# Deformable cross-attention, a diagonal state-space scan, then a sparse expert layer

A Trainium2 kernel in raw Bass, and a series of changes to it. Each change is traced through the code, then its result is given.

Instructions are collected in five queues, one per engine; each marked instruction adds one to its queue's semaphore, and a wait names a mark, which stands for a count of that semaphore, or a load. Attention samples keys and values into PSUM through hat weights and gathers them in `acc`, 64 blocks of 320 columns over 128 partitions. For the scores, 32 steps `w` of four matmuls sum each group of 32 partitions through a sliding window of `zsel` into bank 0, partition `32 * r + w`; `join` then moves value rows over key rows that have been used, and a softmax over five points is spread back by `bsel`. The output projection, a scan along time and a routed layer of 16 experts follow, 15 of them under run-time conditions with registers counting their semaphores.

## The inputs

The reference program's inputs, by name, type and shape:

~~~text
x: float32 [8, 64, 512]
ctx_1024: float32 [8, 1601, 512]
mask_BxS2_if0: int32 [8, 1601]
L0_xattn_Wk: float32 [512, 512]
L0_xattn_bk: float32 [512]
L0_xattn_Wv: float32 [512, 512]
L0_xattn_bv: float32 [512]
L0_xattn_Wq: float32 [512, 512]
L0_xattn_bq: float32 [512]
L0_xattn_Woff: float32 [80, 512]
L0_xattn_boff: float32 [80]
L0_xattn_Wo: float32 [512, 512]
L0_xattn_bo: float32 [512]
L0_attn_log_A: float32 [512]
L0_attn_W_B: float32 [512, 512]
L0_attn_b_B: float32 [512]
L0_attn_W_C: float32 [512, 512]
L0_attn_b_C: float32 [512]
L0_attn_W_D: float32 [512, 512]
L0_attn_b_D: float32 [512]
L0_attn_log_dt: float32 [1]
L0_ffn_router_weight: float32 [16, 512]
L0_ffn_router_bias: float32 [16]
L0_ffn_w_gate: float32 [16, 256, 512]
L0_ffn_w_up: float32 [16, 256, 512]
L0_ffn_w_down: float32 [16, 512, 256]
~~~

## The kernel

This version passes the check below. Parts that the changes do not touch are left out, as marked.

~~~python
from contextlib import ExitStack
import numpy as np
import concourse.bass as bass
from concourse import mybir
P = 128
B, S, D, M = 8, 64, 512, 1601
T = B * S
NT = T // P
KC = D // P
H, NK = 16, 5
HD = D // H
NB = 13
DEAD = 32
E, I = 16, 256
EPS = 1e-5
MAGIC = 12582912.0
ALU = mybir.AluOpType
ACT = mybir.ActivationFunctionType
AX = mybir.AxisListType
F32 = mybir.dt.float32
F16 = mybir.dt.float16
I32 = mybir.dt.int32
C_BOFF, C_REF, C_BQ, C_BB, C_LOGA, C_DT, C_VLD, C_NEGP, C_N = 0, 2, 4, 8, 12, 16, 17, 18, 19
INPUTS = [
    ("x", (T, D), F32), ("ctx", (NB, P, B, KC, P), F32), ("mask", (P, B, 13), I32),
    ("wkv", (P, KC, 2 * D), F32), ("bkv", (1, 2 * D), F32), ("wq", (P, KC, D), F32),
    ("woff", (P, KC, 2, 104), F32), ("cols", (P, C_N), F32), ("loc", (1, T), F32),
    ("sel", (104, 40), F16), ("zsel", (P, 63), F32), ("bsel", (P, 32, P), F16),
    ("ident", (P, P), F32), ("vld", (NB, P, 1), F32), ("wo", (P, 4, D), F32),
    ("rows", (3, D), F32), ("wb", (P, KC, D), F32), ("wc", (P, KC, D), F32),
    ("wd", (P, KC, D), F32), ("rw", (P, KC, E), F32), ("rb", (1, E), F32),
    ("low", (1, 16 + 256), F32), ("ltri", (P, P), F32), ("iota", (1, T), F16),
    ("tokc", (P, 5), F32), ("wgu", (E, P, KC, 2 * I), F32), ("wdn", (E, P, 2, D), F32),
]
class Queue:
    def __init__(self, sem):
        self.sem, self.n, self.at, self.items, self.last = sem, 0, {}, [], None
    def do(self, fn, mark=None, wait=()):
        if mark:
            self.n += 1
            self.at[mark] = self.n
            self.last = mark
        self.items.append((fn, mark, wait))
def emit(q, eng, queues, dsem):
    seen = {}
    for fn, mark, wait in q.items:
        for w in wait:
            who, what = w.split(".", 1)
            sem, value = (dsem[what], 16) if who == "d" else (queues[who].sem, queues[who].at[what])
            if seen.get((who, what) if who == "d" else who, 0) < value:
                seen[(who, what) if who == "d" else who] = value
                eng.wait_ge(sem, value)
        ins = fn()
        if mark:
            ins.then_inc(q.sem, 1)
def program(nc, io, out):
    with ExitStack() as ctx:
        def sb(name, shape, dt=F32):
            return ctx.enter_context(nc.sbuf_tensor(name, shape, dt))
        def sem(name):
            return ctx.enter_context(nc.semaphore(name))
        acc_r = sb("acc_r", [P, 20480])
        kv_r = sb("kv_r", [P, 8192])
        wkv_r = sb("wkv_r", [P, 4096])
        ctx_r = sb("ctx_r", [P, 4096])
        qm_r = sb("qm_r", [P, 4096])
        w_r = sb("w_r", [P, 5120])
        ix = sb("ix", [104, 2 * T])
        rp = sb("rp", [104, 2 * T], F16)
        bkv = sb("bkv", [P, 2 * D])
        sel = sb("sel", [104, 40], F16)
        cols = sb("cols", [P, C_N])
        ident = sb("ident", [P, P])
        mk = sb("mk", [P, B, 13], I32)
        ones = sb("ones", [P, P])
        zsel = sb("zsel", [P, 63])
        st6 = sb("st6", [P, NT, 6])
        st2 = sb("st2", [P, NT, 2])
        rstd = sb("rstd", [P, NT])
        small = sb("small", [P, 64])
        flagi = sb("flagi", [1, 1], I32)
        vcol = sb("vcol", [P, 1])
        tmpg = sb("tmpg", [P, 320])
        rbt = sb("rbt", [P, E])
        lowt = sb("lowt", [P, 272])
        comb = sb("comb", [P, NT, E])
        tokc = sb("tokc", [P, 5])
        cnt = sb("cnt", [1, E], I32)
        slot_rows = sb("slot_rows", [P, (E - 1) * NT], I32)
        psum = ctx.enter_context(nc.psum_tensor("psum", [P, 8, 512], F32))
        def bank(i):
            return psum[:, i, :]
        acc = acc_r[:, :].rearrange("p (u c) -> p u c", c=320)
        kv = kv_r[:, :].rearrange("p (b e) -> p b e", b=B)
        wkv = wkv_r[:, :].rearrange("p (k e) -> p k e", k=KC)
        ctxt = ctx_r[:, :].rearrange("p (b k m) -> p b k m", b=B, k=KC)
        qm = qm_r[:, :].rearrange("p (t n) -> p t n", t=8)
        hat = w_r[:, :].rearrange("p (s r n) -> p s r n", s=2, r=10)
        def part(base, off, n):
            return base[:, off:off + n]
        def tile4(base, off):
            return part(base, off, 2048).rearrange("p (k n) -> p k n", k=4)
        xa, xna, xta, wq, qpt = (tile4(acc_r, 2048 * i) for i in range(5))
        woff = part(acc_r, 10240, KC * 208).rearrange("p (k g c) -> p k g c", k=KC, g=2)
        pos = [acc_r[0:104, 11264 + 1024 * i:12288 + 1024 * i] for i in range(4)]
        loct = acc_r[0:104, 15360:15872]
        bsel = kv_r[:, 0:2048].bitcast(F16).rearrange("p (u c) -> p u c", c=P)
        wo = kv_r[:, 2048:4096].rearrange("p (t n) -> p t n", t=4)
        sc = w_r[:, 0:320]
        ex = w_r[:, 320:640]
        mn = w_r[:, 640:704]
        sm = w_r[:, 704:768]
        rc = w_r[:, 768:832]
        at_hi = w_r[:, 1024:1184].bitcast(F16)
        at_lo = w_r[:, 1184:1344].bitcast(F16)
        ctxp = wkv_r[:, 0:2048].rearrange("p (t n) -> p t n", t=4)
        xr = tile4(ctx_r, 0)
        rowt = ctx_r[:, 2048:2048 + 3 * D].rearrange("p (r n) -> p r n", r=3)
        wb, wc = tile4(qm_r, 0), tile4(qm_r, 2048)
        wd = tile4(w_r, 2048)
        xn2, xt2, bu, coef, xs, xn3, xt3 = (tile4(acc_r, 2048 * i) for i in range(7))
        abar = small[:, 0:4]
        dtc = small[:, 4:5]
        rw = w_r[:, 0:KC * E].rearrange("p (k e) -> p k e", k=KC)
        xh = acc_r[:, 0:1024].bitcast(F16).rearrange("p (m d) -> p m d", m=NT)
        xl = acc_r[:, 1024:2048].bitcast(F16).rearrange("p (m d) -> p m d", m=NT)
        iota = acc_r[:, 2048:2304].bitcast(F16)
        picks = [acc_r[:, 2304 + 256 * i:2560 + 256 * i].bitcast(F16).rearrange("p (m s) -> p m s", m=NT)
                 for i in range(4)]
        xg = acc_r[:, 3328:3840]
        ltri = acc_r[:, 3840:3968]
        silu0 = acc_r[:, 8192:9216]
        hid0 = acc_r[:, 9216:10240].rearrange("p (i n) -> p i n", i=2)
        ys = [acc_r[:, 8192 + 512 * i:8704 + 512 * i] for i in range(10)]
        silu = w_r[:, 512:768]
        hid = w_r[:, 768:1024]
        hidt = w_r[:, 1024:1280]
        rh = w_r[:, 1280:1408].bitcast(F16).rearrange("p (m e c) -> p m e c", m=NT, e=E)
        posm = w_r[:, 1408:1472]
        selc = w_r[:, 1472:1552].rearrange("p (m e) -> p m e", m=5)
        lst = w_r[:, 1552:1556]
        pad = w_r[:, 1556:1557]
        wcol = w_r[:, 1557:1558]
        NW = 4
        wbufs = [kv_r[:, 0:3072], kv_r[:, 3072:6144], acc_r[:, 14336:17408], acc_r[:, 17408:20480]]
        rt = [acc_r[:, 4096 + 1024 * i:5120 + 1024 * i] for i in range(4)]
        Q = {k: Queue(sem("s_" + k)) for k in "vapsg"}
        V, A, PE, SP, GP = Q["v"], Q["a"], Q["p"], Q["s"], Q["g"]
# ... lines 149 to 151 left out
        def load(name, dst, src, wait=()):
            dsem[name] = sem("d_" + name)
            SP.do(lambda: sp.dma_start(dst, src).then_inc(dsem[name], 16), wait=wait)
        auto = [0]
        def v(fn, mark=None, wait=()):
            if mark is None:
                auto[0] += 1
                mark = f"auto{auto[0]}"
            own = ("v." + V.last,) if V.last else ()
            V.do(fn, mark, own + tuple(wait))
        def vi(fn, mark, wait=()):
            V.do(fn, mark, wait)
# ... lines 164 to 169 left out
        load("mask", mk[:, :, :], io["mask"])
        load("sel", sel[:, :], io["sel"])
        load("loc", loct, io["loc"].broadcast_to([104, T]))
        load("ctx0", ctxt, io["ctx"][0])
        load("wkv", wkv, io["wkv"])
        load("bkv", bkv[:, :], io["bkv"].broadcast_to([P, 2 * D]))
        load("zsel", zsel[:, :], io["zsel"])
        load("rb", rbt[:, :], io["rb"].broadcast_to([P, E]))
        load("low", lowt[:, :], io["low"].broadcast_to([P, 272]))
        load("tokc", tokc[:, :], io["tokc"])
        def stats(tag, src, m, wait):
            vi(lambda: ve.bn_stats(st6[:, m, :], src[:, m, :]), f"{tag}.st{m}", wait)
        def layernorm(tag, src, dst):
            for m in range(NT):
                vi(lambda m=m: ve.bn_aggr(st2[:, m, :], st6[:, m, :]), f"{tag}.ag{m}", (f"v.{tag}.st{m}",))
            v(lambda: ve.tensor_scalar(rstd[:, :], st2[:, :, 1], EPS, None, ALU.add), f"{tag}.var")
            A.do(lambda: ae.activation(rstd[:, :], rstd[:, :], ACT.Sqrt), f"{tag}.sd", (f"v.{tag}.var",))
            v(lambda: ve.reciprocal(rstd[:, :], rstd[:, :]), f"{tag}.rs", (f"a.{tag}.sd",))
            for m in range(NT):
                vi(lambda m=m: ve.tensor_scalar(dst[:, m, :], src[:, m, :], st2[:, m, 0:1], rstd[:, m:m + 1],
                                                ALU.subtract, ALU.mult), f"{tag}.xn{m}", (f"v.{tag}.rs",))
        def transposed(tag, src, dst, base, wait):
            for k in range(KC):
                for m in range(NT):
                    PE.do(lambda k=k, m=m: pe.transpose(psum[:, base + k, m * P:(m + 1) * P],
                                                        src[:, m, k * P:(k + 1) * P], ident[:, :]),
                          f"{tag}.t{k}" if m == NT - 1 else None,
# ... lines 197 to 203 left out
        def product(banks, lhs, rhs, n, mark, wait=(), rows=P, cols_=D):
            for k in range(n):
                PE.do(lambda k=k: pe.matmul(banks[0:rows, 0:cols_], lhs(k), rhs(k), start=(k == 0), stop=(k == n - 1)),
                      mark if k == n - 1 else None, wait if k == 0 else ())
        vi(lambda: ve.memset(ones[:, :], 1.0), "ones")
# ... lines 209 to 227 left out
        vi(lambda: ve.tensor_reduce(small[:, 8:16], mk[:, :, :], AX.X, ALU.add), "msum", ("d.mask",))
        PE.do(lambda: pe.matmul(psum[:, 2, 0:B], ones[:, :], small[:, 8:16], start=True, stop=True), "msum",
              ("v.msum", "v.ones", "v.l1.xt2"))
        def kv_proj(j):
            b, half = j // 2, j % 2
            product(bank(4 + j % 4), lambda k: ctxt[:, b, k, :], lambda k: wkv[:, k, half * D:(half + 1) * D], KC,
                    f"kv{j}", ("d.ctx0", "d.wkv", f"v.q{j}" if j < 4 else f"v.kv{j - 4}"))
        def kv_evac(j):
            b, half = j // 2, j % 2
            vi(lambda: ve.scalar_tensor_tensor(out=kv[:, b, half * D:(half + 1) * D],
                                               in0=bkv[:, half * D:(half + 1) * D], scalar=cols[:, C_VLD:C_VLD + 1],
                                               in1=bank(4 + j % 4), op0=ALU.mult, op1=ALU.add),
               f"kv{j}", (f"p.kv{j}", "d.bkv", "d.cols"))
# ... lines 241 to 245 left out
        def pstep(fn, mark=None, wait=()):
            steps.append((fn, mark, wait))
        msb = small[0:104, 16:24]
        inv = small[0:104, 24:32]
        def by_batch(ap):
            return ap.unsqueeze(1).unsqueeze(3).broadcast_to([104, 2, B, S])
        def four(ap):
            return ap.rearrange("p (g b q) -> p g b q", g=2, b=B)
# ... lines 254 to 284 left out
        while steps or evacs:
            for _ in range(3):
                if steps:
                    fn, mark, wait = steps.pop(0)
                    v(fn, mark and "pos." + mark, tuple(wait) + ("d.cols",))
            if evacs and pos_at >= 1 or not steps:
                kv_evac(evacs.pop(0)) if evacs else None
            pos_at += 1
        PE.do(lambda: pe.transpose(psum[0:1, 3, 0:104], small[0:104, 32:33], ident[0:104, 0:104]), "far",
              ("v.pos.far",))
        v(lambda: ve.tensor_reduce(small[0:1, 33:34], psum[0:1, 3, 0:104], AX.X, ALU.max), None, ("p.far",))
# ... lines 296 to 298 left out
        def head_row(t, r):
            h = 2 * t + r // 5
            return h // 8, (h % 8) * 5 + r % 5
        def spread(t, half, c, slot):
            out_ = []
            for i, r in enumerate(range(*chunks[c])):
                g, row = head_row(t, r)
                out_.append(lambda i=i, g=g, row=row: pe.matmul(
                    psum[:, 2 * slot + i // 2, (i % 2) * 256:(i % 2) * 256 + 256],
                    sel[:, row:row + 1].broadcast_to([104, P]),
                    rp[:, g * T + half * 256:g * T + half * 256 + 256], start=True, stop=True))
            return out_
        def hat_abs(s, c, slot):
            r0, r1 = chunks[c]
            n = (r1 - r0) * 256
            src = psum[:, 2 * slot:2 * slot + 2, :].rearrange("p a n -> p (a n)")[:, 0:n]
            return ae.activation(hat[:, s, r0:r1, :].rearrange("p r n -> p (r n)"), src, ACT.Abs,
                                 bias=cols[:, C_NEGP:C_NEGP + 1])
        def hat_low(s, c):
            w = hat[:, s, chunks[c][0]:chunks[c][1], :]
            return ve.tensor_scalar(w, w, 1.0, 1.0, ALU.min, ALU.subtract)
        def sampled(t, half, bb, s, g):
            b = 4 * half + bb
            out_ = []
            for i in range(2):
                h = 2 * t + i
                out_.append(lambda i=i, h=h: pe.matmul(
                    psum[64 * i:64 * i + 64, g, 0:320], kv[:, b, h * 64:(h + 1) * 64],
                    hat[:, s, 5 * i:5 * i + 5, bb * S:(bb + 1) * S], start=True, stop=True))
            return out_
        def weighed(out_, t, b, g):
            return ve.tensor_tensor(out_.rearrange("p (k q) -> p k q", k=NK),
                                    psum[:, g, 0:320].rearrange("p (k q) -> p k q", k=NK),
                                    qm[:, t, b * S:(b + 1) * S].unsqueeze(1).broadcast_to([P, NK, S]), ALU.mult)
        def pe_spread(n, c):
            t, half = units[n]
            x = 3 * n + c
            fns = spread(t, half, c, x % 2)
            w = ("v.pos.rp", "d.sel", "v.flag") + ((f"a.hat{x - 2}",) if x >= 2 else ("a.l1.xt3", "v.l1.xt2"))
            for i, fn in enumerate(fns):
                PE.do(fn, f"sp{x}" if i == len(fns) - 1 else None, w)
        def pe_sample(n, bbs):
            t, half = units[n]
            for bb in bbs:
                y = 4 * n + bb
                w = (f"v.low{3 * n + 2}", "v.kv15") + ((f"v.g{y - 4}",) if y >= 4 else ())
                fns = sampled(t, half, bb, n % 2, 4 + y % 4)
                for i, fn in enumerate(fns):
                    PE.do(fn, f"g{y}" if i == 1 else None, w)
        NU = len(units)
        for n in range(NU + 1):
            if n < NU:
                for c in range(3):
                    if c == 2 and n:
                        pe_sample(n - 1, (0, 1))
                    pe_spread(n, c)
# ... lines 355 to 370 left out
        g_ini = sem("g_ini")
        def rest(eng, who, body, first=None, last=None):
            def run():
                val = eng.value_load(flagi[0:1, 0:1], min_val=0, max_val=1)
# ... lines 375 to 390 left out
        def rest_sp(j):
            sp.dma_start(ctx_r[:, :], io["ctx"].rearrange("j p b k m -> j p (b k m)")[bass.DynSlice(j, 1), :, :]
                         .rearrange("a p n -> (a p) n")).then_inc(g_d, 16)
            sp.dma_start(vcol[:, :], io["vld"][bass.DynSlice(j, 1), :, :].rearrange("a p n -> (a p) n")).then_inc(g_d, 16)
            sp.wait_ge(g_d, 32)
# ... lines 396 to 410 left out
                                        op1=ALU.add).then_inc(g_kvv, 1)
            for n in range(NU):
                t, half = units[n]
                for c in range(3):
                    ve.wait_ge(g_hat, 3 * n + c + 1)
                    hat_low(0, c).then_inc(g_low, 1)
                for bb in range(4):
                    y = 4 * n + bb
                    b = 4 * half + bb
                    ve.wait_ge(g_gp, y + 1)
                    weighed(tmpg[:, :], t, b, 4 + y % 4).then_inc(g_gv, 1)
                    ve.wait_ge(g_gv, 2 * y + 1)
                    ve.tensor_tensor(acc[:, t * 8 + b, :], acc[:, t * 8 + b, :], tmpg[:, :], ALU.add).then_inc(g_gv, 1)
                    ve.wait_ge(g_gv, 2 * y + 2)
        t1g = w_r[0:104, 2560:3584]
        def rest_v_first():
            ve.tensor_scalar(ix[:, :], ix[:, :], float(DEAD + 1 - P - 64), None, ALU.add).then_inc(g_ini, 1)
            ve.wait_ge(g_ini, 1)
        def rest_a(j):
            for n in range(NU):
                for c in range(3):
                    x = 3 * n + c
                    ae.wait_ge(g_sp, x + 1)
                    if n >= 1:
                        ae.wait_ge(g_gp, 4 * n)
                    hat_abs(0, c, x % 2).then_inc(g_hat, 1)
        def rest_p(j):
            pe.wait_ge(g_d, 32)
            for j2 in range(16):
                b, half = j2 // 2, j2 % 2
                if j2 >= 4:
                    pe.wait_ge(g_kvv, j2 - 3)
                for k in range(KC):
                    mm = pe.matmul(bank(4 + j2 % 4), ctxt[:, b, k, :], wkv[:, k, half * D:(half + 1) * D],
                                   start=(k == 0), stop=(k == KC - 1))
                mm.then_inc(g_kvp, 1)
            pe.wait_ge(g_rp, 3)
            pe.wait_ge(g_kvv, 16)
            for n in range(NU):
                t, half = units[n]
                for c in range(3):
                    x = 3 * n + c
                    if x >= 2:
                        pe.wait_ge(g_hat, x - 1)
                    for fn in spread(t, half, c, x % 2):
                        mm = fn()
                    mm.then_inc(g_sp, 1)
                pe.wait_ge(g_low, 3 * n + 3)
                for bb in range(4):
                    y = 4 * n + bb
                    if y >= 4:
                        pe.wait_ge(g_gv, 2 * (y - 3))
                    for fn in sampled(t, half, bb, 0, 4 + y % 4):
                        mm = fn()
                    mm.then_inc(g_gp, 1)
        first_done = ("v.g63", "p.g63", "v.flag")
        SP.do(rest(sp, "s", rest_sp), wait=first_done)
        V.do(rest(ve, "v", rest_v, first=rest_v_first), wait=first_done)
        A.do(rest(ae, "a", rest_a), wait=first_done)
        PE.do(rest(pe, "p", rest_p), wait=first_done)
        vi(lambda: ve.memset(small[0:1, 40:41], 0.0), "rest")
        free = ("v.rest",)
        load("bsel", bsel, io["bsel"], free)
        load("wo", wo, io["wo"], free)
        load("x2", xr, io["x"].rearrange("(m p) d -> p m d", p=P), free)
        load("rows", rowt, io["rows"].unsqueeze(0).broadcast_to([P, 3, D]), free)
        load("wb", wb, io["wb"], free)
        load("wc", wc, io["wc"], free)
        load("wd", wd, io["wd"], free)
        for w in range(32):
            for r in range(4):
                PE.do(lambda w=w, r=r: pe.matmul(psum[32 * r:32 * r + 32, 0, 0:320],
                                                 zsel[32 * r:32 * r + 32, 31 - w:63 - w],
                                                 acc[32 * r:32 * r + 32, 16 * (w // 8) + w % 8 + 8 * (r % 2), :],
                                                 start=(w == 0), stop=(w == 31)),
                      f"score{w // 8}" if w % 8 == 7 and r == 3 else None, ("v.rest", "d.zsel", "a.hat47"))
        for j in range(4):
            for base, q, who in ((0, A, ae), (64, V, ve)):
                def join(j=j, base=base, who=who):
                    dst = acc_r[base:base + 32, 5120 * j:5120 * j + 2560]
                    src = acc_r[base:base + 32, 5120 * j + 2560:5120 * j + 5120]
                    return who.tensor_copy(dst, src) if who is ve else who.activation(dst, src, ACT.Copy)
                q.do(join, f"join{j}", (f"p.score{j}",))
        def kq(ap):
            return ap.rearrange("p (k q) -> p k q", k=NK)
        def qk(ap):
            return ap.rearrange("p (k q) -> p q k", k=NK)
        def over_k(ap):
            return ap.unsqueeze(1).broadcast_to([P, NK, S])
        v(lambda: ve.tensor_copy(sc, psum[:, 0, 0:320]), None, ("p.score3",))
        v(lambda: ve.tensor_reduce(mn, qk(sc), AX.X, ALU.min))
        v(lambda: ve.tensor_tensor(kq(sc), kq(sc), over_k(mn), ALU.subtract), "sc")
        A.do(lambda: ae.activation(ex, sc, ACT.Exp, scale=-0.5 / HD ** 0.5), "ex", ("v.sc",))
        v(lambda: ve.tensor_reduce(sm, qk(ex), AX.X, ALU.add), None, ("a.ex",))
        v(lambda: ve.reciprocal(rc, sm))
        v(lambda: ve.tensor_scalar(rc, rc, -0.5, None, ALU.mult))
        v(lambda: ve.tensor_tensor(kq(ex), kq(ex), over_k(rc), ALU.mult))
        v(lambda: ve.tensor_copy(at_hi, ex), "ahi")
        v(lambda: ve.tensor_tensor(at_lo, ex, at_hi, ALU.subtract), "at")
        for w in range(32):
            u = 16 * (w // 8) + w % 8
            for i, a in enumerate((at_hi, at_lo)):
                PE.do(lambda w=w, i=i, a=a: pe.matmul(psum[:, 4 + w % 4, 0:320], bsel[:, w, :], a, start=(i == 0),
                                                      stop=(i == 1)), f"av{w}" if i else None,
                      ("v.at", "d.bsel") + ((f"v.av{w - 4}",) if w >= 4 else ()))
            vi(lambda w=w, u=u: ve.tensor_tensor(acc[:, u, :], acc[:, u, :], psum[:, 4 + w % 4, 0:320], ALU.mult),
               f"av{w}", (f"p.av{w}", "a.join3", "v.join3"))
            if w % 4 == 3:
                v(lambda w=w, u=u: ve.tensor_reduce(
                    wkv_r[:, (w - 3) * S:(w + 1) * S].rearrange("p (u q) -> p u q", u=4),
                    acc[:, u - 3:u + 1, :].rearrange("p u (k q) -> p u q k", k=NK), AX.X, ALU.add), f"ctx{w}")
        def add_row(r, dst, wait):
            vi(lambda: ve.tensor_tensor(dst, dst, rowt[:, r, :].unsqueeze(1).broadcast_to([P, NT, D]), ALU.add),
               f"row{r}", wait)
        add_row(0, xr, ("d.x2", "d.rows"))
        for m in range(NT):
            product(bank(m), lambda k, m=m: ctxp[:, k, m * P:(m + 1) * P], lambda k: wo[:, k, :], 4, f"o{m}",
                    ("v.ctx31", "d.wo", "v.sc"))
            v(lambda m=m: ve.tensor_tensor(xr[:, m, :], xr[:, m, :], bank(m), ALU.add), f"x1.{m}", (f"p.o{m}",))
            stats("l2", xr, m, (f"v.x1.{m}",))
        layernorm("l2", xr, xn2)
        transposed("l2", xn2, xt2, 4, ("v.av31",))
        v(lambda: None or ve.memset(small[:, 48:49], 0.0))
        A.do(lambda: ae.activation(dtc, cols[:, C_DT:C_DT + 1], ACT.Exp), "dt", ("d.cols",))
        A.do(lambda: ae.activation(abar, cols[:, C_LOGA:C_LOGA + 4], ACT.Exp), "ea", ("v.rest",))
        v(lambda: ve.tensor_scalar(abar, abar, dtc, -1.0, ALU.mult, ALU.mult), "adt", ("a.dt", "a.ea"))
        A.do(lambda: ae.activation(abar, abar, ACT.Exp), "abar", ("v.adt",))
        for k in range(KC):
            v(lambda k=k: ve.tensor_copy(coef[:, k, :], abar[:, k:k + 1].broadcast_to([P, T])), None, ("a.abar",))
        v(lambda: ve.memset(coef.rearrange("p k (b t) -> p k b t", b=B)[:, :, :, 0:1], 0.0), "coef")
        for m in range(4):
            product(bank(m), lambda k, m=m: wb[:, k, m * P:(m + 1) * P], lambda k: xt2[:, k, :], KC, f"bu{m}",
                    ("a.l2.xt3", "v.l2.xt2", "d.wb", "v.x1.3"))
            v(lambda m=m: ve.tensor_scalar(bu[:, m, :], bank(m), cols[:, C_BB + m:C_BB + m + 1], dtc, ALU.add,
                                           ALU.mult), f"bu{m}", (f"p.bu{m}",))
            v(lambda m=m: ve.tensor_tensor_scan(xs[:, m, :], coef[:, m, :], bu[:, m, :], 0.0, ALU.mult, ALU.add),
              f"xs{m}")
        add_row(1, xr, ("v.l2.xn3",))
        v(lambda: ve.tensor_copy(small[:, 49:50], small[:, 48:49]))
        add_row(2, xr, ("v.row1",))
        for m in range(NT):
            for i in range(2 * KC):
                lhs, w, k = (xt2, wd, i) if i < KC else (xs, wc, i - KC)
                PE.do(lambda m=m, i=i, lhs=lhs, w=w, k=k: pe.matmul(
                    bank(4 + m), lhs[:, k, m * P:(m + 1) * P], w[:, k, :], start=(i == 0), stop=(i == 7)),
                    f"y{m}" if i == 7 else None, ("d.wd", "d.wc") if i < KC else (f"v.xs{k}",))
            v(lambda m=m: ve.tensor_tensor(xr[:, m, :], xr[:, m, :], bank(4 + m), ALU.add), f"x2.{m}", (f"p.y{m}",))
            stats("l3", xr, m, (f"v.x2.{m}",))
        NE = E - 1
# ... lines 560 to 564 left out
        def prepare(eng, name, own=()):
            def run():
                regs = [eng.alloc_register(f"{name}_cnt{n}") for n in range(NE)]
                eng.reg_load(regs, cnt[0:1, 1:E])
                counts[eng] = [eng.snap(r, donate=True, min_val=0, max_val=T) for r in regs]
                for what, regs, value in (
                        ("now", now, 1), ("this", this, 2), ("b1", base1, 1), ("b2", base2, 1), ("n16", now16, 16)):
                    regs[eng] = eng.alloc_register(f"{name}_{what}")
                    eng.reg_mov(regs[eng], value)
                for s in own:
                    eng.sem_inc(s, 1)
            return run
        def pick(dst, n, i):
            for m in range(NT):
                c = m * E + n + 1
                op = ve.tensor_scalar(dst[:, m, :], iota[:, i * P:(i + 1) * P], posm[:, c:c + 1], None, ALU.is_equal)
            return op
# ... lines 582 to 591 left out
        for m in range(NT):
            for k in range(KC):
                PE.do(lambda m=m, k=k: pe.matmul(psum[:, 4, m * E:(m + 1) * E], xt3[:, k, m * P:(m + 1) * P],
                                                 rw[:, k, :], start=(k == 0), stop=(k == 3)),
                      "route" if m == 3 and k == 3 else None, ("a.l3.xt3", "v.l3.xt2", "d.rw", "v.x2.3"))
        s0, s1, s2, s3 = rt
        scr = s0[:, 0:64]
# ... lines 599 to 644 left out
        def weights(e):
            w = wbufs[e % NW]
            return w[:, 0:2048].rearrange("p (k n) -> p k n", k=KC), w[:, 2048:3072].rearrange("p (i n) -> p i n", i=2)
# ... lines 648 to 657 left out
        v(lambda: ve.tensor_tensor(hid0.rearrange("p i n -> p (i n)"), silu0,
                                   psum[:, 2:4, :].rearrange("p a n -> p (a n)"), ALU.mult), "h0",
          ("a.si0", "p.gu0.3"))
        PE.do(lambda: pe.matmul(psum[:, 4, 64:128], ltri, msel, start=True, stop=False), None, ("v.selc", "d.ltri"))
        PE.do(lambda: pe.matmul(psum[:, 4, 64:128], ones[:, :], selc[:, 0:4, :].rearrange("p m e -> p (m e)"),
                                start=False, stop=True))
        PE.do(lambda: pe.matmul(psum[:, 5, 0:E], ones[:, :], sel0, start=True, stop=True), "before")
        v(lambda: ve.scalar_tensor_tensor(out=posm, in0=psum[:, 4, 64:128], scalar=1.0, in1=msel, op0=ALU.add,
                                          op1=ALU.mult), None, ("p.before",))
# ... lines 667 to 684 left out
        for m in range(NT):
            if m == 2:
                PE.do(prepare(pe, "p", [p_lo, p_hi, p_list, p_turn, p_gate, p_down]), wait=ready)
            product(bank((6, 7, 4, 5)[m]), lambda k, m=m: hid0[:, k, m * P:(m + 1) * P], lambda k: dn0[:, k, :], 2,
                    f"gd0.{m}", ("d.wdn0", "v.h0", "a.scr") + (("v.cnt",) if m >= 2 else ()))
# ... lines 690 to 694 left out
        def tiles(eng, tile, empty=None, tail=None, start=None, end=None):
            def run():
                c = counts[eng]
                def before(n, fn):
                    if n:
                        with eng.If(c[n - 1] > 0):
                            fn()
                for n in range(NE):
                    if start:
                        start(n)
                    def level(i):
# ... lines 706 to 709 left out
                        with eng.If(c[n] > P * i):
# ... lines 711 to 713 left out
                            level(i + 1)
                        if i and tail:
                            with eng.Else():
                                tail(n, i - 1)
                        if not i and empty:
                            with eng.Else():
                                empty(n, before)
# ... lines 721 to 724 left out
        def pe_turn():
            pe.wait_ge(v_hid, now[pe])
            for c in range(2):
                tr = pe.transpose(psum[:, 2, c * P:(c + 1) * P], hid[:, c * P:(c + 1) * P], ident[:, :])
            tr.then_inc(p_turn, 1)
        def pe_down(n):
            dn = weights(n + 1)[1]
            pe.wait_ge(dsem[f"wdn{n + 1}"], 16)
            pe.wait_ge(a_turn, now[pe])
            for c in range(2):
                mm = pe.matmul(bank(4), hidt[:, c * P:(c + 1) * P], dn[:, c, :], start=(c == 0), stop=(c == 1))
            mm.then_inc(p_down, 1)
        def pe_both(n):
            pe_turn()
            pe_down(n)
        def pe_tile(n, i, before):
# ... lines 741 to 748 left out
            for k in range(KC):
                for j, part_ in enumerate((xh, xl)):
                    for m in range(NT):
                        mm = pe.matmul(psum[:, 5 * (k // 2), (k % 2) * P:(k % 2 + 1) * P],
                                       part_[:, m, k * P:(k + 1) * P], pk[:, m, :],
                                       start=(j == 0 and m == 0), stop=(j == 1 and m == NT - 1))
                if k % 2:
                    mm.then_inc(p_hi if k == 3 else p_lo, 1)
# ... lines 757 to 776 left out
        def pick_first(n):
            if n < NE:
                ve.wait_ge(v_first, n)
                pick(picks[2 + n % 2], n, 0).then_inc(v_first, 1)
# ... lines 781 to 807 left out
        def v_empty(n, before):
            if n + 1 < NE:
                ve.wait_ge(p_list, now[ve])
                pick_first(n + 1)
        def a_turned():
            ae.wait_ge(p_turn, now[ae])
            ae.activation(hidt, psum[:, 2, 0:256], ACT.Copy).then_inc(a_turn, 1)
        def a_down(n, i):
            ae.wait_ge(p_down, now[ae])
            if i == 0:
                y, ready = ys[6 + (n - 1) % 4], base2
            else:
                y, ready = ys[3 * (n % 2) + i - 1], base1
            ae.wait_ge(g_sum, ready[ae])
            ae.activation(y, bank(4), ACT.Copy).then_inc(a_y, 1)
        def a_both(n):
            a_turned()
            a_down(n + 1, 0)
        a_at = {}
        def a_start(n):
            if n == 0:
                a_at[0] = ae.alloc_register("a_at")
                ae.reg_mov(a_at[0], 1)
            ae.reg_mov(base2[ae], base1[ae])
            ae.reg_mov(base1[ae], a_at[0])
            ae.reg_mov(a_at[0], now[ae])
# ... lines 834 to 848 left out
        def g_scatter(y, n, i):
            j = NT * n + i
            gp.sem_inc(g_turn, 1)
            gp.indirect_dma_start(out, bass.IndirectOffsetOnAxis(slot_rows[:, j:j + 1].bitcast(mybir.dt.uint32), 0),
                                  y, None, bounds_check=T + P - 1, oob_is_err=True,
                                  compute_op=ALU.add).then_inc(g_dma, 16)
            gp.wait_ge(g_dma, now16[gp])
            gp.sem_inc(g_sum, 1)
            gp.reg_add(now16[gp], now16[gp], 16)
        def g_tile(n, i, before):
            if i:
                gp.wait_ge(a_y, now[gp])
                gp.wait_ge(v_rows, now[gp])
                g_scatter(ys[3 * (n % 2) + i - 1], n, i - 1)
        def g_tail(n, last):
            gp.wait_ge(a_y, now[gp])
            gp.wait_ge(v_rows, now[gp])
            g_scatter(ys[6 + n % 4], n, last)
# ... lines 867 to 871 left out
        def load_weights(e, wait=()):
            w = wbufs[e % NW]
            load(f"wgu{e}", w[:, 0:2048].rearrange("p (k n) -> p k n", k=KC), io["wgu"][e], wait)
            load(f"wdn{e}", w[:, 2048:3072].rearrange("p (i n) -> p i n", i=2), io["wdn"][e], wait)
# ... lines 876 to 879 left out
        def s_start(n):
            e = n + NW
            if n and e < E:
                w = wbufs[e % NW]
                sp.wait_ge(p_down, now[sp])
                sp.wait_ge(dsem[f"wgu{n}"], 16)
                sp.wait_ge(dsem[f"wdn{n}"], 16)
                sp.dma_start(w[:, 0:2048].rearrange("p (k n) -> p k n", k=KC), io["wgu"][e]).then_inc(
                    dsem[f"wgu{e}"], 16)
                sp.dma_start(w[:, 2048:3072].rearrange("p (i n) -> p i n", i=2), io["wdn"][e]).then_inc(
                    dsem[f"wdn{e}"], 16)
        V.do(tiles(ve, v_tile, empty=v_empty))
        A.do(tiles(ae, a_tile, empty=lambda n, before: before(n, lambda: a_both(n - 1)), start=a_start,
                   end=lambda: a_both(NE - 1)), wait=("v.pick0", "v.xl", "v.rh"))
        PE.do(tiles(pe, pe_tile, empty=lambda n, before: before(n, lambda: pe_both(n - 1)),
                    end=lambda: pe_both(NE - 1)), wait=("v.pick0", "v.xl", "v.x3.3", "v.rh"))
        GP.do(lambda: gp.wait_ge(s_out, 16 * (NT + 1)))
        GP.do(tiles(gp, g_tile, tail=g_tail))
        GP.do(lambda: gp.sem_inc(g_end, 1))
        SP.do(tiles(sp, lambda n, i, before: None, start=s_start))
        SP.do(lambda: sp.wait_ge(s_out, 16 * (NT + 1)))
        SP.do(lambda: sp.wait_ge(g_end, 1))
        SP.do(lambda: None, wait=[f"d.{w}{e}" for e in range(E - NW, E) for w in ("wgu", "wdn")])
        block = ctx.enter_context(nc.Block())
        @block.sync
        def _(eng):
            emit(SP, eng, Q, dsem)
        @block.vector
        def _(eng):
            emit(V, eng, Q, dsem)
        @block.scalar
        def _(eng):
            emit(A, eng, Q, dsem)
        @block.tensor
        def _(eng):
            emit(PE, eng, Q, dsem)
        @block.gpsimd
        def _(eng):
            emit(GP, eng, Q, dsem)
def laid_out(a):
    def kt(w):
        return np.ascontiguousarray(w.T.reshape(KC, P, w.shape[0]).transpose(1, 0, 2))
    f = np.float32
    c = a["ctx_1024"]
    ring = np.zeros((B, NB * P, D), c.dtype)
    ring[:, 0:DEAD] = c[:, M - DEAD:]
    ring[:, DEAD + 1:M + 1] = c[:, :M - DEAD]
    ctx = ring.reshape(B, NB, P, KC, P).transpose(1, 4, 0, 3, 2)
    mask = np.zeros((B, P * 13), a["mask_BxS2_if0"].dtype)
    mask[:, :M] = a["mask_BxS2_if0"]
    wk, wv = a["L0_xattn_Wk"], a["L0_xattn_Wv"]
    order = np.stack([np.arange(D).reshape(H, HD), D + np.arange(D).reshape(H, HD)], 1)
    odd = np.arange(H) // 2 % 2 == 1
    order[odd] = order[odd][:, ::-1]
    order = order.ravel()
    wkv = np.concatenate([wk, wv])[order]
    bkv = np.concatenate([a["L0_xattn_bk"], a["L0_xattn_bv"]])[order][None]
    woff = np.zeros((2, 104, D), f)
    boff = np.zeros((2, 104), f)
    ref = np.zeros((2, 104), f)
    for g in range(2):
        for o in (0, 64):
            woff[g, o:o + 40] = a["L0_xattn_Woff"][40 * g:40 * g + 40]
            boff[g, o:o + 40] = a["L0_xattn_boff"][40 * g:40 * g + 40]
            ref[g, o:o + 40] = np.tile(np.arange(NK) - 3, 8)
    cols = np.zeros((P, C_N), f)
    cols[0:104, C_BOFF:C_BOFF + 2] = boff.T
    cols[0:104, C_REF:C_REF + 2] = ref.T
    cols[:, C_BQ:C_BQ + 4] = a["L0_xattn_bq"].reshape(4, P).T
    cols[:, C_BB:C_BB + 4] = a["L0_attn_b_B"].reshape(4, P).T
    cols[:, C_LOGA:C_LOGA + 4] = a["L0_attn_log_A"].reshape(4, P).T
    cols[:, C_DT] = a["L0_attn_log_dt"][0]
    p = np.arange(P)
    row = np.arange(NB * P).reshape(NB, P, 1)
    vld = ((row != DEAD) & (row <= M)).astype(f)
    cols[:, C_VLD] = vld[0, :, 0]
    cols[:, C_NEGP] = 64 - p
    sel = np.zeros((104, 40), np.float16)
    sel[np.arange(40), np.arange(40)] = 1
    sel[64 + np.arange(40), np.arange(40)] = 1
    zsel = np.zeros((P, 63), f)
    zsel[:, 31] = 1
    bsel = np.zeros((P, 32, P), np.float16)
    wo = np.zeros((P, 4, D), f)
    wot = a["L0_xattn_Wo"].T.reshape(4, 4, HD, D)
    for i, at in enumerate((32, 96, 0, 64)):
        wo[at:at + 32] = wot[:, i].transpose(1, 0, 2)
        for w in range(32):
            bsel[32 * (2 * (i % 2) + i // 2) + w, w, at:at + 32] = 1
    low4 = (np.arange(4)[None, :] < np.arange(4)[:, None]).astype(f)
    low16 = (np.arange(16)[None, :] < np.arange(16)[:, None]).astype(f)
    wg, wu = a["L0_ffn_w_gate"], a["L0_ffn_w_up"]
    wgu = np.concatenate([wg, wu], 1).transpose(0, 2, 1).reshape(E, KC, P, 2 * I).transpose(0, 2, 1, 3)
    wdn = a["L0_ffn_w_down"].transpose(0, 2, 1).reshape(E, 2, P, D).transpose(0, 2, 1, 3)
    return {
        "x": a["x"].reshape(T, D), "ctx": ctx, "mask": mask.reshape(B, P, 13).transpose(1, 0, 2), "wkv": kt(wkv),
        "bkv": bkv, "wq": kt(a["L0_xattn_Wq"]),
        "woff": woff.transpose(2, 0, 1).reshape(KC, P, 2, 104).transpose(1, 0, 2, 3), "cols": cols,
        "loc": np.tile(np.arange(S), B).astype(f)[None], "sel": sel, "zsel": zsel, "bsel": bsel,
        "ident": np.eye(P, dtype=f), "vld": vld, "wo": wo,
        "rows": np.stack([a["L0_xattn_bo"], a["L0_attn_b_C"], a["L0_attn_b_D"]]), "wb": kt(a["L0_attn_W_B"]),
        "wc": kt(a["L0_attn_W_C"]), "wd": kt(a["L0_attn_W_D"]), "rw": kt(a["L0_ffn_router_weight"]),
        "rb": a["L0_ffn_router_bias"][None], "low": np.concatenate([low4.ravel(), low16.ravel()])[None],
        "ltri": (p[:, None] < p[None, :]).astype(f), "iota": np.arange(T).astype(np.float16)[None],
        "tokc": np.concatenate([p[:, None] + P * np.arange(NT)[None] + 1, p[:, None] + T + 1], 1).astype(f),
        "wgu": wgu, "wdn": wdn,
    }
def kernel(**inputs):
    import concourse.bacc as _bacc
    from concourse import mybir as _mybir
    from concourse.bass_utils import run_bass_kernel_spmd as _run
    nc = _bacc.Bacc("TRN2", target_bir_lowering=False, num_devices=1)
    data = laid_out({k: np.asarray(v) for k, v in inputs.items()})
    arrays, io = {}, {}
    for name, shape, dt in INPUTS:
        a = np.ascontiguousarray(data[name])
        assert a.shape == shape, (name, a.shape)
        arrays[f"in_{name}"] = a
        io[name] = nc.dram_tensor(f"in_{name}", shape, dt, kind="ExternalInput").ap()
    out = nc.dram_tensor("out_0", (T + P, D), F32, kind="ExternalOutput").ap()
    program(nc, io, out)
    r = _run(nc, [arrays], core_ids=[0])
    return r.results[0]["out_0"][0:T].reshape(B, S, D)
~~~

## The check

Each version is built for the chip and then run in the instruction-level simulator with its race detector on. The run must end, and the outputs must be finite and agree with the reference within bounds. A version can fail by a data race (a PSUM bank conflict among them), a semaphore race, a deadlock, NaN or inf, wrong values, a read of memory that it has not written, or a refusal by the build. The simulator fills memory that was never written with NaN and refuses most reads of bytes that still belong to an earlier tile.

## Change 1, to the kernel above

~~~diff
--- before.py
+++ after.py
@@ -25,7 +25,7 @@
     ("x", (T, D), F32), ("ctx", (NB, P, B, KC, P), F32), ("mask", (P, B, 13), I32),
     ("wkv", (P, KC, 2 * D), F32), ("bkv", (1, 2 * D), F32), ("wq", (P, KC, D), F32),
     ("woff", (P, KC, 2, 104), F32), ("cols", (P, C_N), F32), ("loc", (1, T), F32),
-    ("sel", (104, 40), F16), ("zsel", (P, 63), F32), ("bsel", (P, 32, P), F16),
+    ("sel", (104, 40), F16), ("zsel", (P, 160), F32), ("bsel", (P, 32, P), F16),
     ("ident", (P, P), F32), ("vld", (NB, P, 1), F32), ("wo", (P, 4, D), F32),
     ("rows", (3, D), F32), ("wb", (P, KC, D), F32), ("wc", (P, KC, D), F32),
     ("wd", (P, KC, D), F32), ("rw", (P, KC, E), F32), ("rb", (1, E), F32),
@@ -73,7 +73,7 @@
         ident = sb("ident", [P, P])
         mk = sb("mk", [P, B, 13], I32)
         ones = sb("ones", [P, P])
-        zsel = sb("zsel", [P, 63])
+        zsel = sb("zsel", [P, 160])
         st6 = sb("st6", [P, NT, 6])
         st2 = sb("st2", [P, NT, 2])
         rstd = sb("rstd", [P, NT])
@@ -478,7 +478,7 @@
         load("wc", wc, io["wc"], free)
         load("wd", wd, io["wd"], free)
         for w in range(32):
-            for r in range(4):
+            for r in (0, 2, 1, 3):
                 PE.do(lambda w=w, r=r: pe.matmul(psum[32 * r:32 * r + 32, 0, 0:320],
                                                  zsel[32 * r:32 * r + 32, 31 - w:63 - w],
                                                  acc[32 * r:32 * r + 32, 16 * (w // 8) + w % 8 + 8 * (r % 2), :],
@@ -957,7 +957,7 @@
     sel = np.zeros((104, 40), np.float16)
     sel[np.arange(40), np.arange(40)] = 1
     sel[64 + np.arange(40), np.arange(40)] = 1
-    zsel = np.zeros((P, 63), f)
+    zsel = np.zeros((P, 160), f)
     zsel[:, 31] = 1
     bsel = np.zeros((P, 32, P), np.float16)
     wo = np.zeros((P, 4, D), f)
~~~

The change widens `zsel` from 63 to 160 columns in `INPUTS`, the buffer and `laid_out`, and issues the score matmuls in the order 0, 2, 1, 3. Two things are to be checked: whether the window `31 - w:63 - w` still holds its only one at column `w`, and whether the matmul marked `score{w // 8}` is the last of its group to be issued.

`INPUTS`, `sb("zsel", [P, 160])` and `np.zeros((P, 160), f)` agree, so the load fills all 160 columns. `zsel[:, 31] = 1` remains the only nonzero column. The slice `31 - w:63 - w` runs from 31:63 to 0:32, and buffer column 31 is window column 31 - (31 - w) = `w`. Each matmul therefore adds its group's sum at partition `32 * r + w` and zero at the 31 others. The buffer grows by 388 bytes per partition; the printed buffers sum to under 196 KiB, within the 208 KiB usable.

The order `(0, 2, 1, 3)` ends with `r` 3, which carries the mark. Matmuls complete in program order, so `p.score{j}` counts after `r` 0 and `r` 2 have read rows 0 to 31 and 64 to 95, the rows that the two `join` copies overwrite. At `w` = 31 the same count follows all four writes to bank 0, so the copy into `sc` reads finished sums. The four groups write four separate quadrants, so swapping `r` 1 and 2 disturbs no accumulation.

Verdict: it passes the check.

Result: the version passed the check.

## Change 2, to the kernel above

~~~diff
--- before.py
+++ after.py
@@ -478,12 +478,12 @@
         load("wc", wc, io["wc"], free)
         load("wd", wd, io["wd"], free)
         for w in range(32):
-            for r in range(4):
+            for r in (3, 2, 1, 0):
                 PE.do(lambda w=w, r=r: pe.matmul(psum[32 * r:32 * r + 32, 0, 0:320],
                                                  zsel[32 * r:32 * r + 32, 31 - w:63 - w],
                                                  acc[32 * r:32 * r + 32, 16 * (w // 8) + w % 8 + 8 * (r % 2), :],
                                                  start=(w == 0), stop=(w == 31)),
-                      f"score{w // 8}" if w % 8 == 7 and r == 3 else None, ("v.rest", "d.zsel", "a.hat47"))
+                      f"score{w // 8}" if w % 8 == 7 and r == 0 else None, ("v.rest", "d.zsel", "a.hat47"))
         for j in range(4):
             for base, q, who in ((0, A, ae), (64, V, ve)):
                 def join(j=j, base=base, who=who):
~~~

The score matmuls of each `w` are issued with `r` running 3, 2, 1, 0, and the mark moves from `r == 3` to `r == 0`. Two things are to be checked: whether `p.score{j}` counts only after all matmuls that read the `acc` rows `join` overwrites, and whether each quadrant of bank 0 keeps its own accumulation from `w == 0` to `w == 31`.

For each `w` the order is now 3, 2, 1, 0, and the mark is given at `w % 8 == 7 and r == 0`, the fourth matmul of its step. Matmuls complete in program order, so when `p.score{j}` counts, every read for `w` up to 8j + 7 is done. `join` writes rows 0 to 31 on the scalar engine, which `r` 0 reads, and rows 64 to 95 on the vector engine, which `r` 2 reads; `r` 2 is issued two places before the mark. For `w` = 31 the count also follows the last write of all four groups, so the copy into `sc` is ordered too.

Group `r` writes only `psum[32 * r:32 * r + 32, 0, 0:320]`, one 32-partition quadrant of bank 0. A matmul with `start` clears the written-bits of its bank only on the quadrants it writes (the Trainium skill, "PSUM — Partial Sum Buffer"). Each quadrant gets one `start` at `w` 0 and 31 accumulating matmuls after it, in ascending `w`, whatever the order of `r` inside a step.

Verdict: it passes the check.

Result: the version passed the check.

## Change 3, on top of change 1

~~~diff
--- before.py
+++ after.py
@@ -478,9 +478,9 @@
         load("wc", wc, io["wc"], free)
         load("wd", wd, io["wd"], free)
         for w in range(32):
-            for r in (0, 2, 1, 3):
-                PE.do(lambda w=w, r=r: pe.matmul(psum[32 * r:32 * r + 32, 0, 0:320],
-                                                 zsel[32 * r:32 * r + 32, 31 - w:63 - w],
+            for r in range(4):
+                PE.do(lambda w=w, r=r: pe.matmul(psum[64 * (r % 2):64 * (r % 2) + 64, r // 2, 0:320],
+                                                 zsel[32 * r:32 * r + 32, 31 - w:95 - w],
                                                  acc[32 * r:32 * r + 32, 16 * (w // 8) + w % 8 + 8 * (r % 2), :],
                                                  start=(w == 0), stop=(w == 31)),
                       f"score{w // 8}" if w % 8 == 7 and r == 3 else None, ("v.rest", "d.zsel", "a.hat47"))
~~~

Each score matmul now takes a 64-column `zsel` window and writes 64 partitions, in bank 0 for `r` 0 and 1 and bank 1 for 2 and 3. Two things are to be checked: whether partition `32 * r + w` of the bank copied into `sc` holds group `r`'s score, and whether `a.hat47` covers every earlier read of both banks.

The slice `31 - w:95 - w` has 64 columns, lies inside the 160 of `zsel`, and holds its one at column `w`, below 32. Group `r` therefore lands at partition `64 * (r % 2) + w` of bank `r // 2`, with zeros at the 63 others. Group 0 fills partitions 0 to 31 of bank 0 and group 1 fills 64 to 95. Groups 2 and 3 go to bank 1, while `ve.tensor_copy(sc, psum[:, 0, 0:320])` reads bank 0 alone. `bsel` still takes weights from rows `32 * (2 * (i % 2) + i // 2) + w`, so groups 1 and 3 find zeros, which the softmax turns into five equal weights, and group 2 finds group 1's scores.

`hat_abs` reads banks 0 and 1 for even `x` and banks 2 and 3 for odd `x`; `x` = 46 is the last on banks 0 and 1, and the wait for `a.hat47` stands behind it. The order is sound, but three of the four groups weigh their sampled values wrongly, and the error passes through `wo` into the output.

Verdict: it gives wrong values.

Result: the version gave wrong values.

~~~text
output 0 (8, 64, 512): relative error 4.860e-02 (under 2e-2 is asked for); farthest at (7, 14, 148): 0.7593639492988586 for 1.1118018627166748
~~~

## Change 4, on top of change 2

~~~diff
--- before.py
+++ after.py
@@ -478,7 +478,7 @@
         load("wc", wc, io["wc"], free)
         load("wd", wd, io["wd"], free)
         for w in range(32):
-            for r in (3, 2, 1, 0):
+            for r in range(4):
                 PE.do(lambda w=w, r=r: pe.matmul(psum[32 * r:32 * r + 32, 0, 0:320],
                                                  zsel[32 * r:32 * r + 32, 31 - w:63 - w],
                                                  acc[32 * r:32 * r + 32, 16 * (w // 8) + w % 8 + 8 * (r % 2), :],
~~~

The score matmuls of each `w` return to the order 0, 1, 2, 3, while the mark stays on `r == 0`. Two things are to be checked: whether `p.score{j}` covers the `r == 2` matmul whose `acc` rows 64 to 95 `join` overwrites on the vector engine, and whether `p.score3` covers every write to the bank 0 partitions copied into `sc`.

The mark is given at `w % 8 == 7 and r == 0`, and `range(4)` issues `r` 0 first, so `p.score0` counts when `w` = 7, `r` = 0 completes. The matmuls for `r` 1, 2 and 3 come later in TensorE's order, and that count says nothing of them. The scalar engine's `join0` writes columns 0 to 2559 of rows 0 to 31, and the last score matmul to read them is the marked one itself. The vector engine's `join0` writes rows 64 to 95, columns 0 to 2559, on the same count, and `r` = 2 reads `acc[64:96, 7, :]`, columns 2240 to 2559, two matmuls after the mark. No other wait stands on that copy, so write and read race on `acc_r`.

At `w` = 31, `r` 1, 2 and 3 write partitions 32 to 127 of bank 0 after `p.score3`. The copy into `sc` waits for that count and for `v.join3`, which waits for the same one, so it can read unfinished sums. This second fault comes later, since `join0` to `join3` precede the copy on the vector queue.

Verdict: it fails with a data race.

Result: the version failed with a data race.

~~~text
RaceCondition: Single-core race (core 0)
WRITE(acc_r) without proper synchronization with prior op READ(acc_r) which is PE instruction #425, but this WRITE is only synchronized with PE instructions through #423.
Prior Instruction I-6176 :  PE Matmult out=[dt.float32@psum_set+262144:[[4096, 32], [1, 320]]] in=[dt.float32@acc_r_set+1312960:[[20480, 32], [1, 320]], dt.float32@zsel_set+4056:[[63, 32], [1, 32]]] start_tensor_calc=False stop_tensor_calc=False tile_size=(32, 32) tile_position=(64, 64) 
Current Instruction I-1428 : DVE TensorCopy wait:S[s_p]>=141 out=[dt.float32@acc_r_set+1310720:[[20480, 32], [1, 2560]]] in=[dt.float32@acc_r_set+1313280:[[20480, 32], [1, 2560]]]  update:S[s_v]++1
~~~

## Change 5, on top of change 1

~~~diff
--- before.py
+++ after.py
@@ -478,9 +478,9 @@
         load("wc", wc, io["wc"], free)
         load("wd", wd, io["wd"], free)
         for w in range(32):
-            for r in (0, 2, 1, 3):
-                PE.do(lambda w=w, r=r: pe.matmul(psum[32 * r:32 * r + 32, 0, 0:320],
-                                                 zsel[32 * r:32 * r + 32, 31 - w:63 - w],
+            for r in range(4):
+                PE.do(lambda w=w, r=r: pe.matmul(psum[0:128, r, 0:320],
+                                                 zsel[32 * r:32 * r + 32, 31 - w:159 - w],
                                                  acc[32 * r:32 * r + 32, 16 * (w // 8) + w % 8 + 8 * (r % 2), :],
                                                  start=(w == 0), stop=(w == 31)),
                       f"score{w // 8}" if w % 8 == 7 and r == 3 else None, ("v.rest", "d.zsel", "a.hat47"))
~~~

Each score matmul now takes a 128-column `zsel` window and writes all 128 partitions of bank `r`, with `r` in ascending order. Two things are to be checked: whether every window `31 - w:159 - w` stays inside `zsel` with its one at column `w`, and whether `psum[:, 0, 0:320]`, copied into `sc`, holds the scores of all four groups at partitions `32 * r + w`.

The slice `31 - w:159 - w` runs from 31:159 at `w` 0 to 0:128 at `w` 31, so it stays inside the 160 columns of `zsel`. Buffer column 31 is window column `w` each time, the only one, and `w` is below 32. The first place holds.

The output is now `psum[0:128, r, 0:320]`, so group `r` puts its sums at partitions 0 to 31 of bank `r` and adds zeros at partitions 32 to 127. The wait for `a.hat47` frees all four banks, and the mark on `r` 3 is on the last matmul of its step, so the order is sound. The copy `ve.tensor_copy(sc, psum[:, 0, 0:320])` still reads bank 0 only: rows 0 to 31 are group 0, and the other 96 rows are zero. The softmax gives those rows five equal weights. `bsel` takes the weights of groups 1, 2 and 3 from rows 32 to 127, so three of four groups average their five samples regardless of score, and the attention output is wrong.

Verdict: it gives wrong values.

Result: the version gave wrong values.

~~~text
output 0 (8, 64, 512): relative error 4.322e-02 (under 2e-2 is asked for); farthest at (5, 60, 246): 0.912358820438385 for 1.2147352695465088
~~~
